# A change to a kernel

A Trainium2 kernel in Tile. Each change is traced through the code before it is run; then its result is given, and at the end why.

## The inputs

The reference program's inputs, by name, type and shape:

~~~text
x: float32 [2, 1024, 256]
ctx_1024: float32 [2, 77, 256]
mask_BxSxS2_ik1: int32 [2, 1024, 77]
L0_attn_Wq: float32 [256, 256]
L0_attn_Wk: float32 [256, 256]
L0_attn_Wv: float32 [256, 256]
L0_attn_rel_table: float32 [511, 16]
L0_attn_gamma: float32 [256]
L0_attn_beta: float32 [256]
L0_xattn_Wq: float32 [16, 256, 16]
L0_xattn_Wk: float32 [16, 256, 16]
L0_xattn_Wv: float32 [16, 256, 16]
L0_xattn_Wu: float32 [256, 256]
L0_xattn_bu: float32 [256]
L0_ffn_W1: float32 [8, 256, 1024]
L0_ffn_b1: float32 [8, 1024]
L0_ffn_W2: float32 [8, 1024, 256]
L0_ffn_b2: float32 [8, 256]
L0_ffn_gate_W: float32 [256, 8]
L0_ffn_shared_W: float32 [256, 256]
L0_ffn_shared_b: float32 [256]
L0_ffn_gamma: float32 [256]
L0_ffn_beta: float32 [256]
~~~

## The kernel

This version passes the check below.

~~~python
from contextlib import ExitStack
import concourse.bass as bass
import concourse.tile as tile
from concourse import mybir
from concourse.masks import make_identity
from concourse._compat import with_exitstack
F32 = mybir.dt.float32
I32 = mybir.dt.int32
AF = mybir.ActivationFunctionType
ALU = mybir.AluOpType
AX = mybir.AxisListType
P = 128
B = 2
S = 1024
D = 256
H = 16
DH = 16
N = B * S
NT = N // P
QT = S // P
NG = 4
T2 = 77
E = 8
HID = 1024
NH = HID // P
LAG = 10
TS = 256
NTE = (2 * N + E * (TS - 1)) // TS
NS = NTE * TS // P
FLAT = 510
M_TAB = 1016
@with_exitstack
def decoder_kernel(
    ctx: ExitStack,
    tc: tile.TileContext,
    x: bass.AP,
    context: bass.AP,
    mask: bass.AP,
    a_wq: bass.AP,
    a_wk: bass.AP,
    a_wv: bass.AP,
    a_relT: bass.AP,
    a_gamma: bass.AP,
    a_beta: bass.AP,
    c_wq: bass.AP,
    c_wk: bass.AP,
    c_wv: bass.AP,
    c_wu: bass.AP,
    c_bu: bass.AP,
    f_w1: bass.AP,
    f_b1: bass.AP,
    f_w2: bass.AP,
    f_b2: bass.AP,
    f_gate: bass.AP,
    f_sw: bass.AP,
    f_sb: bass.AP,
    f_gamma: bass.AP,
    f_beta: bass.AP,
    out: bass.AP,
):
    nc = tc.nc
    const = ctx.enter_context(tc.tile_pool(name="const", bufs=1))
    small = ctx.enter_context(tc.tile_pool(name="small", bufs=4))
    work = ctx.enter_context(tc.tile_pool(name="work", bufs=2))
    psum = ExitStack()
    ctx.enter_context(psum)
    def banks(name, bufs):
        return psum.enter_context(tc.tile_pool(name=name, bufs=bufs, space=bass.MemoryType.PSUM))
    ring = banks("ring", 8)
    def one(name):
        return ring.tile([P, 512], F32, tag="one", name=name)
    flip = [0]
    def evacuate(dst, src):
        flip[0] ^= 1
        if flip[0]:
            nc.vector.tensor_copy(dst, src)
        else:
            nc.scalar.copy(dst, src)
    dram = ctx.enter_context(tc.tile_pool(name="dram", bufs=1, space=bass.MemoryType.DRAM))
    xnd = dram.tile([N, D], F32, name="xnd")
    pairs = dram.tile([2 * N, D], F32, name="pairs")
    xs = const.tile([P, NT, D], F32, name="xs")
    xf = x.rearrange("b s d -> (b s) d")
    outf = out.rearrange("b s d -> (b s) d")
    def load_x(c):
        nc.sync.dma_start(
            out=xs[:, 4 * c : 4 * c + 4, :],
            in_=xf[512 * c : 512 * c + 512, :].rearrange("(t p) d -> p t d", p=P),
        )
    def load_rows(src, name, cols, pool=const):
        t = pool.tile([P, 2, cols], F32, name=name)
        nc.scalar.dma_start(out=t, in_=src.rearrange("(kc p) f -> p kc f", p=P))
        return t
    def load_bcast(src, name):
        t = const.tile([P, D], F32, name=name)
        nc.sync.dma_start(out=t, in_=src.rearrange("(o d) -> o d", o=1).to_broadcast([P, D]))
        return t
    def load_heads(src, name, pool, eng):
        t = pool.tile([P, 2, H, DH], F32, name=name)
        for kc in range(2):
            eng.dma_start(
                out=t[:, kc, :, :], in_=src[:, kc * P : (kc + 1) * P, :].rearrange("h p k -> p h k")
            )
        return t.rearrange("p kc h k -> p kc (h k)")
    ident = const.tile([P, P], F32, name="ident")
    nhalf = const.tile([P, NT], F32, name="nhalf")
    xnT = const.tile([P, 2, N], F32, name="xnT")
    keep = ExitStack()
    kp = keep.enter_context(tc.tile_pool(name="keep", bufs=1))
    bias_o = kp.tile([P, B, QT, D], F32, name="bias_o")
    att = ExitStack()
    at1 = att.enter_context(tc.tile_pool(name="at1", bufs=1))
    at2 = att.enter_context(tc.tile_pool(name="at2", bufs=2))
    first = ExitStack()
    fst = first.enter_context(tc.tile_pool(name="fst", bufs=1))
    def norm_scale(mv, n, eps):
        r = small.tile([P, NT], F32, tag="rstd", name="rstd")
        nc.vector.tensor_scalar(r[:, :n], mv[:, :, 1], eps, None, ALU.add)
        nc.gpsimd.tensor_tensor(r[:, :n], r[:, :n], nhalf[:, :n], ALU.pow)
        return r
    def stats(src, n):
        st = small.tile([P, NT, 6], F32, tag="bnst", name="bnst")
        mv = small.tile([P, NT, 2], F32, tag="bnmv", name="bnmv")
        for t in range(n):
            nc.vector.bn_stats(st[:, t, :], src[:, t, :])
            nc.vector.bn_aggr(mv[:, t, :], st[:, t, :])
        return mv[:, :n, :]
    def scales(c, live=None):
        mv = stats(xs[:, 4 * c : 4 * c + 4, :], 4)
        r = norm_scale(mv, 4, 1e-5)
        if live is not None:
            nc.vector.tensor_tensor(r[:, :4], r[:, :4], live, ALU.mult)
        return mv, r
    def scaled(c, mv, r):
        xn = work.tile([P, 4, D], F32, tag="xn", name="xn")
        for t in range(4):
            nc.vector.tensor_scalar(
                xn[:, t, :],
                xs[:, 4 * c + t, :],
                mv[:, t, 0:1],
                r[:, t : t + 1],
                ALU.subtract,
                ALU.mult,
            )
        return xn
    def normalized(c, live=None):
        return scaled(c, *scales(c, live))
    def transposed(xn, dst):
        pt = big("pxT")
        for kc in range(2):
            for t in range(4):
                nc.tensor.transpose(
                    pt[:, kc, t * P : (t + 1) * P], xn[:, t, kc * P : (kc + 1) * P], ident
                )
        evacuate(dst, pt)
    def add_rows(c, row):
        src = xs[:, 4 * c : 4 * c + 4, :]
        nc.gpsimd.tensor_tensor(src, src, row.unsqueeze(1).to_broadcast([P, 4, D]), ALU.add)
    def affine_residual(o, dst, c, gamma, eps):
        mv = stats(o, 4)
        r = norm_scale(mv, 4, eps)
        for t in range(4):
            nc.vector.scalar_tensor_tensor(
                o[:, t, :], o[:, t, :], mv[:, t, 0:1], gamma, ALU.subtract, ALU.mult
            )
        for t in range(4):
            nc.vector.scalar_tensor_tensor(
                dst[:, t, :], o[:, t, :], r[:, t : t + 1], xs[:, 4 * c + t, :], ALU.mult, ALU.add
            )
    tab = at1.tile([P, M_TAB], F32, name="tab")
    flat_of = at1.tile([P, 1], F32, name="flat_of")
    vaug = at1.tile([P, QT, H, 32, B], F32, name="vaug")
    own, extra, use = (
        [const.tile([P, 1], F32, name=f"{n}{i}") for i in range(2)] for n in ("own", "extra", "use")
    )
    shifts = [at1.tile([P, 4, NG, 32], F32, name=f"shift{i}") for i in range(2)]
    vx = const.tile([P, B, H, 2, DH], F32, name="vx")
    hsel = const.tile([P, 4], F32, name="hsel")
    wqk, raws = {}, {}
    ordered = tc.manual_schedule(
        engines={nc.tensor.engine, nc.vector.engine, nc.scalar.engine, nc.gpsimd.engine}
    )
    ordered.__enter__()
    make_identity(nc, ident)
    nc.gpsimd.memset(nhalf, -0.5)
    load_x(0)
    for name, src in (("wk", a_wk), ("wq", a_wq)):
        raws[name] = load_rows(src, f"{name}raw", D, fst)
    load_x(1)
    cx = fst.tile([P, B, D], F32, name="cx")
    for b in range(B):
        nc.sync.dma_start(out=cx[:T2, b, :], in_=context[b])
    cwk = load_heads(c_wk, "cwk", fst, nc.scalar)
    load_x(2)
    cwv = load_heads(c_wv, "cwv", fst, nc.scalar)
    wv = load_rows(a_wv, "wv", D, fst)
    load_x(3)
    for a in range(8):
        nc.sync.dma_start(out=flat_of[16 * a : 16 * a + 16, :], in_=a_relT[:, FLAT : FLAT + 1])
    mk = fst.tile([P, NT, T2], I32, name="mk")
    nc.sync.dma_start(out=mk, in_=mask.rearrange("b (t p) k -> p (b t) k", p=P))
    beta_a = load_bcast(a_beta, "beta_a")
    nc.vector.memset(vaug[:, : QT // 2], 0.0)
    nc.gpsimd.memset(vaug[:, QT // 2 :], 0.0)
    nc.gpsimd.memset(vaug.rearrange("p k h r b -> p (k h) r b")[:, :, DH, :], 1.0)
    i32 = ident.rearrange("p (g r) -> p g r", r=32)
    for i in range(2):
        nc.vector.tensor_reduce(own[i], i32[:, :, DH * i : DH * i + DH], AX.XY, ALU.add)
        nc.vector.tensor_reduce(extra[i], i32[:, :, DH * (1 - i)], AX.X, ALU.add)
        nc.vector.tensor_tensor(use[i], own[i], extra[i], ALU.add)
    nc.vector.tensor_reduce(
        hsel, ident.rearrange("p (a j r) -> p j a r", a=2, j=4), AX.XY, ALU.add
    )
    nc.vector.tensor_scalar(hsel, hsel, 0.25, None, ALU.mult)
    for name, raw in raws.items():
        w = at1.tile([P, 2, 2, 4, 2, DH], F32, name=f"{name}2")
        for G in range(2):
            for kc in range(2):
                nc.scalar.copy(
                    w[:, kc, G],
                    raw[:, kc, P * G : P * G + P].rearrange("p (i h d) -> p h i d", i=2, h=4),
                )
        wqk[name] = w.rearrange("p kc g h i d -> p kc (g h i d)")
    def rest_of_loads():
        nc.vector.tensor_copy(tab[:, FLAT - 7 :], flat_of.to_broadcast([P, M_TAB - FLAT + 7]))
        for a in range(8):
            nc.sync.dma_start(
                out=tab[16 * a : 16 * a + 16, : FLAT + 1 - a], in_=a_relT[:, a : FLAT + 1]
            )
        for m in shifts:
            nc.gpsimd.memset(m, 0.0)
        nc.gpsimd.memset(vx, 0.0)
    gamma_a = load_bcast(a_gamma, "gamma_a")
    bu = load_bcast(c_bu, "bu")
    fgw = const.tile([P, 2, E], F32, name="fgw")
    nc.sync.dma_start(out=fgw, in_=f_gate.rearrange("(kc p) f -> p kc f", p=P))
    cwq = load_heads(c_wq, "cwq", const, nc.sync)
    cwu = const.tile([P, 2, D], F32, name="cwu")
    nc.sync.dma_start(out=cwu, in_=c_wu.rearrange("(kc p) f -> p kc f", p=P))
    tokens = {}
    def measure_tokens(c):
        tokens[c] = scales(c)
    def scale_tokens(c):
        tokens[c] = scaled(c, *tokens[c])
    def turn_tokens(c):
        xn = tokens.pop(c)
        for kc in range(2):
            pt = one("pxT")
            for t in range(4):
                nc.tensor.transpose(
                    pt[:, t * P : (t + 1) * P], xn[:, t, kc * P : (kc + 1) * P], ident
                )
            dst = xnT[:, kc, 512 * c : 512 * c + 512]
            if kc == 0 and c < 2:
                nc.vector.tensor_copy(dst, pt)
            else:
                nc.scalar.copy(dst, pt)
    def values(c, u):
        b, k0 = c // 2, 4 * (c % 2) + 2 * u
        pv = one("pv").rearrange("p (t f) -> p t f", f=D)
        for t in range(2):
            tt = 4 * c + 2 * u + t
            for kc in range(2):
                nc.tensor.matmul(
                    pv[:, t, :],
                    lhsT=xnT[:, kc, tt * P : (tt + 1) * P],
                    rhs=wv[:, kc, :],
                    start=(kc == 0),
                    stop=(kc == 1),
                )
        nc.scalar.copy(
            vaug[:, k0 : k0 + 2, :, 0:DH, b], pv.rearrange("p t (h d) -> p t h d", h=H)
        )
    vsum = at1.tile([P, H, DH, B], F32, name="vsum")
    def add_values():
        nc.gpsimd.tensor_tensor(vsum, vaug[:, 0, :, 0:DH, :], vaug[:, 1, :, 0:DH, :], ALU.add)
        for kt in range(2, QT):
            nc.gpsimd.tensor_tensor(vsum, vsum, vaug[:, kt, :, 0:DH, :], ALU.add)
    def flat_bias():
        pf = one("pflat")
        nc.tensor.matmul(
            pf,
            lhsT=tab[:, FLAT : FLAT + P],
            rhs=vsum.rearrange("p h d b -> p (h d b)"),
            start=True,
            stop=True,
        )
        pf = pf.rearrange("p (h d b) -> p h d b", b=B, d=DH)
        for g in range(NG):
            if 960 - 64 * (4 * g + 3) >= FLAT:
                for b in range(B):
                    nc.scalar.copy(
                        bias_o[:, b, :, 64 * g : 64 * g + 64].rearrange(
                            "p t (h d) -> p t h d", h=4
                        ),
                        pf[:, 4 * g : 4 * g + 4, :, b].unsqueeze(1).to_broadcast([P, QT, 4, DH]),
                    )
    bTs = {}
    def bias_half(g, half):
        if half == 0:
            bTs[g] = at1.tile([P, S], F32, tag="bT", name=f"bT{g}")
        bq = bTs[g].rearrange("p (qd qm) -> p qd qm", qm=16)
        flat = 960 - 64 * (4 * g + 3) + 512 * half >= FLAT
        pb = one("pb")
        for kt in range(QT):
            for hh in range(4):
                h = 4 * g + hh
                m0 = FLAT if flat else 8 * kt + 960 - 64 * h + 512 * half
                nc.tensor.matmul(
                    pb[32 * hh : 32 * hh + 32, : 1 if flat else 512],
                    lhsT=vaug[:, kt, h, 0:DH, :].rearrange("p d b -> p (d b)"),
                    rhs=tab[:, m0 : m0 + (1 if flat else 512)],
                    start=(kt == 0),
                    stop=(kt == QT - 1),
                )
        src = (
            pb[:, 0:1].unsqueeze(2).to_broadcast([P, 64, 8])
            if flat
            else pb.rearrange("p (m r) -> p r m", r=64)[:, ::-1, :]
        )
        nc.scalar.copy(bq[:, :, 8 * half : 8 * half + 8], src)
    def bias_turn(g, u):
        pbt = one("pbt").rearrange("p (t f) -> p t f", f=P)
        for t in range(4):
            nc.tensor.transpose(
                pbt[:, t, :], bTs[g][:, (4 * u + t) * P : (4 * u + t + 1) * P], ident
            )
        pbt = pbt.rearrange("p t (h d b) -> p t h d b", h=4, b=B)
        for b in range(B):
            nc.scalar.copy(
                bias_o[:, b, 4 * u : 4 * u + 4, 64 * g : 64 * g + 64].rearrange(
                    "p t (h d) -> p t h d", h=4
                ),
                pbt[:, :, :, :, b],
            )
    mb = const.tile([P, NT, T2], F32, name="mb")
    live = const.tile([P, NT], F32, name="live")
    cxT = fst.tile([P, 2, B, T2], F32, name="cxT")
    kbd = const.tile([P, 2, B, 4, T2], F32, name="kbd")
    def context_turn():
        pc = one("pc").rearrange("p (kc f) -> p kc f", kc=2)
        for kc in range(2):
            for b in range(B):
                nc.tensor.transpose(
                    pc[:, kc, b * T2 : (b + 1) * T2],
                    cx[:T2, b, kc * P : (kc + 1) * P],
                    ident[:T2, :T2],
                )
        nc.scalar.copy(cxT.rearrange("p kc b t -> p kc (b t)"), pc[:, :, : B * T2])
    def context_keys(G):
        pk = one("pk")
        for kc in range(2):
            nc.tensor.matmul(
                pk[:, : B * T2],
                lhsT=cwk[:, kc, P * G : P * G + P],
                rhs=cxT[:, kc, :, :].rearrange("p b t -> p (b t)"),
                start=(kc == 0),
                stop=(kc == 1),
            )
        for j in range(4):
            nc.scalar.mul(
                kbd[:, G, :, j, :],
                pk[:, : B * T2].rearrange("p (b t) -> p b t", b=B),
                hsel[:, j : j + 1],
            )
    def context_values(b):
        pv = one("pcv")
        for kc in range(2):
            nc.tensor.matmul(
                pv[:T2, :D],
                lhsT=cxT[:, kc, b, :],
                rhs=cwv[:, kc, :],
                start=(kc == 0),
                stop=(kc == 1),
            )
        for i in range(2):
            nc.scalar.copy(
                vx[:T2, b, i::2, i, :],
                pv[:T2, :D].rearrange("p (h i d) -> p i h d", i=2, d=DH)[:, i, :, :],
            )
    def mask_bias():
        nc.vector.tensor_scalar(mb, mk, 0, -1000000000.0, ALU.is_equal, ALU.mult)
        nc.vector.tensor_reduce(live, mb, AX.X, ALU.max)
        nc.vector.tensor_scalar(live, live, 0.0, None, ALU.is_ge)
    halves = [(b, g, qb) for b in range(B) for g in range(NG) for qb in range(2)]
    units = {}
    outs = {}
    def project(w, name, j):
        b, G = w // 2, w % 2
        cols = slice(512 * j, 512 * j + 512)
        pp = one("pp")
        for kc in range(2):
            nc.tensor.matmul(
                pp,
                lhsT=wqk[name][:, kc, P * G : P * G + P],
                rhs=xnT[:, kc, b * S + 512 * j : b * S + 512 * j + 512],
                start=(kc == 0),
                stop=(kc == 1),
            )
        if name == "wq":
            if j == 0:
                units[w, "q"] = at2.tile([P, S], F32, tag="qc", name=f"qc{w}")
            nc.scalar.copy(units[w, "q"][:, cols], pp)
            return
        for i in range(2):
            if j == 0:
                units[w, "k", i] = at2.tile([P, S], F32, tag=f"kT{i}", name=f"kT{i}_{w}")
            nc.vector.tensor_scalar(
                units[w, "k", i][:, cols], pp, own[i][:, 0:1], extra[i][:, 0:1], ALU.mult, ALU.add
            )
    pieces = [("wk", 0), ("wq", 0), ("wk", 1), ("wq", 1)]
    largest = {}
    def stream_a(n, hh):
        h, r = n // 8, n % 8
        b, g, qb = halves[h]
        if h not in largest:
            largest[h] = at2.tile([P, 4, 4, 2], F32, tag="mx", name=f"mx{h}", bufs=3)
        qt, kh = r // 2, r % 2
        s = one("sA")
        r0, q0 = 32 * hh, 512 * qb + P * qt
        nc.tensor.matmul(
            s,
            lhsT=units[h // 4, "q"][r0 : r0 + 32, q0 : q0 + P],
            rhs=units[h // 4, "k", g % 2][r0 : r0 + 32, 512 * kh : 512 * kh + 512],
            start=True,
            stop=True,
        )
        nc.vector.tensor_reduce(
            largest[h][:, qt, hh : hh + 1, kh], s, AX.X, ALU.max
        )
    shifted = {}
    def shift_queries(h):
        b, g, qb = halves[h]
        i = g % 2
        shift = shifts[i]
        nc.vector.tensor_reduce(
            shift[:, :, :, DH * (1 - i)], largest.pop(h), AX.X, ALU.max, negate=True
        )
        qh = at2.tile([P, 512], F32, tag="qB", name=f"qB{h}")
        pm = one("pm")
        for t in range(4):
            nc.tensor.transpose(
                pm[:, P * t : P * t + P], shift[:, t, :, :].rearrange("p h r -> p (h r)"), ident
            )
        nc.vector.scalar_tensor_tensor(
            qh,
            units[h // 4, "q"][:, 512 * qb : 512 * qb + 512],
            use[i][:, 0:1],
            pm,
            ALU.mult,
            ALU.add,
        )
        shifted[h] = qh
    powers = {}
    def stream_b(m, hh):
        h, kt = m // 8, m % 8
        b, g, qb = halves[h]
        r0 = 32 * hh
        s = one("sB")
        nc.tensor.matmul(
            s,
            lhsT=units[h // 4, "k", g % 2][r0 : r0 + 32, kt * P : (kt + 1) * P],
            rhs=shifted[h][r0 : r0 + 32, :],
            start=True,
            stop=True,
        )
        powers[m, hh] = atp.tile([P, 512], F32, tag="pt", name="pt")
        nc.scalar.activation(powers[m, hh], s, AF.Exp, scale=1.0 / 16.0)
    sums = {}
    def times_v(m):
        h, kt = m // 8, m % 8
        b, g, qb = halves[h]
        av = one("av")
        for hh in range(4):
            nc.tensor.matmul(
                av[32 * hh : 32 * hh + 32, :],
                lhsT=vaug[:, kt, 4 * g + hh, :, b],
                rhs=powers.pop((m, hh)),
                start=True,
                stop=True,
            )
        if kt == 0:
            sums[h] = atp.tile([P, 512], F32, tag="avs", name=f"avs{h}", bufs=2)
            nc.scalar.copy(sums[h], av)
            return
        part = atp.tile([P, 512], F32, tag="part", name=f"part{m}", bufs=3)
        nc.scalar.copy(part, av)
        nc.gpsimd.tensor_tensor(sums[h], sums[h], part, ALU.add)
    def collect(h):
        b, g, qb = halves[h]
        if (b, qb) not in outs:
            outs[b, qb] = kp.tile([P, 4, D], F32, tag="o", name=f"o{b}{qb}", bufs=2)
        o, avs = outs[b, qb], sums.pop(h)
        rs = small.tile([P, 4, 4], F32, tag="rs", name="rs")
        po = one("po").rearrange("p (t f) -> p t f", f=P)
        for t in range(4):
            nc.tensor.transpose(po[:, t, :], avs[:, t * P : (t + 1) * P], ident)
        po = po.rearrange("p t (h r) -> p t h r", r=32)
        nc.vector.reciprocal(rs, po[:, :, :, DH])
        nc.vector.tensor_tensor(
            o[:, :, 64 * g : 64 * g + 64].rearrange("p t (h d) -> p t h d", h=4),
            po[:, :, :, 0:DH],
            rs.unsqueeze(3).to_broadcast([P, 4, 4, DH]),
            ALU.mult,
        )
        og = o[:, :, 64 * g : 64 * g + 64]
        nc.gpsimd.tensor_tensor(
            og, og, bias_o[:, b, 4 * qb : 4 * qb + 4, 64 * g : 64 * g + 64], ALU.add
        )
        if g == NG - 1:
            c = 2 * b + qb
            affine_residual(o, xs[:, 4 * c : 4 * c + 4, :], c, gamma_a, 1e-3)
    steps = 8 * len(halves)
    turns = [("a", 0), ("b", 1), ("a", 2), ("b", 3), ("b", 0), ("a", 1), ("b", 2), ("a", 3)]
    between = {
        0: [lambda: values(0, 0)],
        1: [lambda: values(0, 1), lambda: measure_tokens(2)],
        2: [lambda: values(1, 0), lambda: scale_tokens(2), lambda: turn_tokens(2)],
        3: [lambda: values(1, 1), lambda: measure_tokens(3)],
        4: [lambda: values(2, 0), lambda: scale_tokens(3), lambda: turn_tokens(3)],
        5: [lambda: values(2, 1)],
        6: [lambda: values(3, 0)],
        7: [lambda: values(3, 1), add_values],
        16: [flat_bias],
        20: [lambda: bias_half(2, 0)],
        22: [lambda: bias_half(2, 1)],
        24: [lambda: bias_turn(2, 0), lambda: bias_turn(2, 1)],
        26: [lambda: bias_half(3, 0)],
        28: [lambda: bias_half(3, 1)],
        30: [lambda: bias_turn(3, 0), lambda: bias_turn(3, 1)],
    }
    between.update({40 + 4 * c: [lambda c=c: add_rows(c, beta_a)] for c in range(4)})
    measure_tokens(0)
    scale_tokens(0)
    turn_tokens(0)
    measure_tokens(1)
    scale_tokens(1)
    project(0, "wk", 0)
    project(0, "wq", 0)
    turn_tokens(1)
    project(0, "wk", 1)
    project(0, "wq", 1)
    rest_of_loads()
    mask_bias()
    context_turn()
    for G in range(2):
        context_keys(G)
    for b in range(B):
        context_values(b)
    for n in range(steps + LAG + 4):
        m = n - LAG
        w, r = n // 32, n % 32
        for job in between.get(n, []):
            job()
        if n == 9:
            first.close()
            atp = att.enter_context(tc.tile_pool(name="atp", bufs=12))
        if w + 1 < 2 * B and r in range(12, 28, 4):
            project(w + 1, *pieces[(r - 12) // 4])
        if n % 8 == 1 and 8 < n < steps + 8:
            shift_queries(n // 8 - 1)
        for stream, hh in turns:
            if stream == "a" and n < steps:
                stream_a(n, hh)
            if stream == "b" and 0 <= m < steps:
                stream_b(m, hh)
        if 1 <= m <= steps:
            times_v(m - 1)
        if m % 8 == 3 and 0 < m < steps + 8 and m // 8 >= 1:
            collect(m // 8 - 1)
    ordered.__exit__(None, None, None)
    att.close()
    psum.close()
    ps2, ps1 = banks("ps2", 3), banks("ps1", 2)
    def big(name):
        return ps2.tile([P, 2, 512], F32, tag="big", name=name)
    def one(name):
        return ps1.tile([P, 512], F32, tag="one", name=name)
    logits = const.tile([P, NT, E], F32, name="logits")
    with tc.tile_pool(name="cr2", bufs=2) as cr2:
        qxs, probs, PTs = {}, {}, {}
        def queries(c):
            cols = slice(512 * c, 512 * c + 512)
            transposed(normalized(c, live[:, 4 * c : 4 * c + 4]), xnT[:, :, cols])
            add_rows(c, bu)
            qxs[c] = cr2.tile([P, 2, 512], F32, tag="qx", name=f"qx{c}")
            pq = big("pq")
            for G in range(2):
                for kc in range(2):
                    nc.tensor.matmul(
                        pq[:, G, :],
                        lhsT=cwq[:, kc, P * G : P * G + P],
                        rhs=xnT[:, kc, cols],
                        start=(kc == 0),
                        stop=(kc == 1),
                    )
            nc.scalar.copy(qxs[c], pq)
        def scores(i):
            c, t = i // 4, i % 4
            b = c // 2
            st = cr2.tile([P, H, T2], F32, tag="st", name=f"st{i}", bufs=4)
            off = mb[:, i, :].unsqueeze(1).unsqueeze(1).to_broadcast([P, 2, 4, T2])
            for G in range(2):
                s = big("sC")
                for f in range(2):
                    nc.tensor.matmul(
                        s[:, f, : 4 * T2],
                        lhsT=qxs[c][64 * f : 64 * f + 64, G, P * t : P * t + P],
                        rhs=kbd[64 * f : 64 * f + 64, G, b, :, :].rearrange("p j t -> p (j t)"),
                        start=True,
                        stop=True,
                    )
                nc.vector.tensor_tensor(
                    st[:, 8 * G : 8 * G + 8, :].rearrange("p (f j) t -> p f j t", f=2),
                    s[:, :, : 4 * T2].rearrange("p f (j t) -> p f j t", t=T2),
                    off,
                    ALU.add,
                )
            cm = small.tile([P, H], F32, tag="cm", name="cm")
            nc.vector.tensor_reduce(cm, st, AX.X, ALU.max)
            nc.gpsimd.tensor_tensor(
                st, st, cm.unsqueeze(2).to_broadcast([P, H, T2]), ALU.subtract
            )
            nc.scalar.activation(st, st, AF.Exp)
            cs = small.tile([P, H], F32, tag="cs", name="cs")
            nc.vector.tensor_reduce(cs, st, AX.X, ALU.add)
            nc.vector.reciprocal(cs, cs)
            nc.gpsimd.tensor_tensor(st, st, cs.unsqueeze(2).to_broadcast([P, H, T2]), ALU.mult)
            probs[i] = st
        def turn(i):
            c, t = i // 4, i % 4
            if t == 0:
                PTs[c] = cr2.tile([P, H, 512], F32, tag="PT", name=f"PT{c}")
            st = probs.pop(i)
            for G in range(2):
                pp = big("ppT").rearrange("p a (h f) -> p (a h) f", f=P)
                for h in range(8):
                    nc.tensor.transpose(pp[:T2, h, :], st[:, 8 * G + h, :], ident)
                nc.scalar.copy(
                    PTs[c][:T2, 8 * G : 8 * G + 8, P * t : P * t + P], pp[:T2, :, :]
                )
        def attend(c):
            b = c // 2
            PT = PTs.pop(c)
            oT = cr2.tile([P, 2, 512], F32, tag="oT", name=f"oT{c}")
            for G in range(2):
                po = one("pco")
                for i in range(2):
                    for r in range(4):
                        h = 8 * G + 2 * r + i
                        nc.tensor.matmul(
                            po[32 * r : 32 * r + 32, :],
                            lhsT=vx[:T2, b, h, :, :].rearrange("p i d -> p (i d)"),
                            rhs=PT[:T2, h, :],
                            start=(i == 0),
                            stop=(i == 1),
                        )
                nc.scalar.copy(oT[:, G, :], po)
            for u in range(2):
                pu = one("pu").rearrange("p (t f) -> p t f", f=D)
                for t in range(2):
                    for G in range(2):
                        nc.tensor.matmul(
                            pu[:, t, :],
                            lhsT=oT[:, G, P * (2 * u + t) : P * (2 * u + t) + P],
                            rhs=cwu[:, G, :],
                            start=(G == 0),
                            stop=(G == 1),
                        )
                x2 = xs[:, 4 * c + 2 * u : 4 * c + 2 * u + 2, :]
                nc.vector.tensor_tensor(x2, x2, pu, ALU.add)
        def gate(c):
            xn = normalized(c)
            nc.sync.dma_start(
                out=xnd[512 * c : 512 * c + 512, :].rearrange("(t p) d -> p t d", p=P), in_=xn
            )
            transposed(xn, xnT[:, :, 512 * c : 512 * c + 512])
            pg = one("pg")
            for t in range(4):
                for kc in range(2):
                    nc.tensor.matmul(
                        pg[:, E * t : E * t + E],
                        lhsT=xnT[:, kc, (4 * c + t) * P : (4 * c + t + 1) * P],
                        rhs=fgw[:, kc, :],
                        start=(kc == 0),
                        stop=(kc == 1),
                    )
            nc.vector.tensor_copy(
                logits[:, 4 * c : 4 * c + 4, :],
                pg[:, : 4 * E].rearrange("p (t e) -> p t e", e=E),
            )
        with tc.manual_schedule(engines={nc.tensor.engine}):
            queries(0)
            for i in range(NT + 7):
                if i < NT:
                    scores(i)
                if 0 <= i - 2 < NT:
                    turn(i - 2)
                if i % 4 == 1 and i + 3 < NT:
                    queries(i // 4 + 1)
                if i % 4 == 3 and i > 3:
                    attend(i // 4 - 1)
                if i % 4 == 2 and i > 6:
                    gate(i // 4 - 2)
    keep.close()
    wmoe = ctx.enter_context(tc.tile_pool(name="wmoe", bufs=3))
    with tc.tile_pool(name="ff1", bufs=1) as ff1, ExitStack() as later:
        srt = ExitStack()
        fs = srt.enter_context(tc.tile_pool(name="fs", bufs=1))
        fsw = load_rows(f_sw, "fsw", D)
        fsb = load_bcast(f_sb, "fsb")
        gamma_f = load_bcast(f_gamma, "gamma_f")
        beta_f = load_bcast(f_beta, "beta_f")
        for c in range(4):
            add_rows(c, beta_f)
        b2 = ff1.tile([E, D], F32, name="b2")
        nc.scalar.dma_start(out=b2, in_=f_b2)
        b1 = ff1.tile([E * NH, P], F32, name="b1")
        nc.scalar.dma_start(out=b1, in_=f_b1.rearrange("e (hc p) -> (e hc) p", p=P))
        b1T = ff1.tile([P, E * NH], F32, name="b1T")
        pb1 = one("pb1")
        nc.tensor.transpose(pb1[:, : E * NH], b1, ident[: E * NH, : E * NH])
        nc.vector.tensor_copy(b1T, pb1[:, : E * NH])
        rank = ff1.tile([P, E], F32, name="rank")
        for e in range(E):
            nc.gpsimd.memset(rank[:, e : e + 1], float(E - e))
        def counted(name, pattern, base, mult, shape):
            i = ff1.tile(shape, I32, name=f"{name}_i")
            nc.gpsimd.iota(i, pattern=pattern, base=base, channel_multiplier=mult)
            f = ff1.tile(shape, F32, name=name)
            nc.gpsimd.tensor_copy(f, i)
            return f
        iota_p = counted("iota_p", [[1, P]], 0, 0, [P, P])
        iota_e = counted("iota_e", [[1, E]], 0, 0, [P, E])
        thresh = counted("thresh", [[TS, E]], 0, 0, [P, E])
        pair_no = counted("pair_no", [[N, 2], [P, NT]], 1, 1, [P, 2, NT])
        ones = ff1.tile([P, P], F32, name="ones")
        nc.gpsimd.memset(ones, 1.0)
        before = ff1.tile([P, P], F32, name="before")
        nc.gpsimd.affine_select(
            out=before, in_=ones, compare_op=ALU.is_gt, fill=0.0, base=0,
            pattern=[[1, P]], channel_multiplier=-1,
        )
        shape = [P, NT, E]
        def gt(name):
            return ff1.tile(shape, F32, name=name)
        def g1(name):
            return ff1.tile([P, NT], F32, name=name)
        def over(v):
            return v.unsqueeze(2).to_broadcast(shape)
        pr, cand = gt("pr"), gt("cand")
        lm = g1("lm")
        nc.vector.tensor_reduce(lm, logits, AX.X, ALU.max)
        nc.vector.tensor_tensor(pr, logits, over(lm), ALU.subtract)
        nc.scalar.activation(pr, pr, AF.Exp)
        nc.vector.tensor_reduce(lm, pr, AX.X, ALU.add)
        nc.vector.reciprocal(lm, lm)
        nc.vector.tensor_tensor(pr, pr, over(lm), ALU.mult)
        hots = ff1.tile([P, 2, NT, E], F32, name="hots")
        tops = ff1.tile([P, 2, NT], F32, name="tops")
        for i in range(2):
            best, hot = g1(f"best{i}"), hots[:, i, :, :]
            nc.vector.tensor_reduce(tops[:, i, :], pr, AX.X, ALU.max)
            nc.vector.tensor_tensor(cand, pr, over(tops[:, i, :]), ALU.is_equal)
            nc.vector.tensor_tensor(
                cand, cand, rank.unsqueeze(1).to_broadcast(shape), ALU.mult
            )
            nc.vector.tensor_reduce(best, cand, AX.X, ALU.max)
            nc.vector.tensor_tensor(hot, cand, over(best), ALU.is_equal)
            if i == 0:
                nc.vector.tensor_scalar(cand, hot, 2.0, None, ALU.mult)
                nc.vector.tensor_tensor(pr, pr, cand, ALU.subtract)
        acca = ff1.tile([P, NT + 9, E], F32, name="acca")
        accb = ff1.tile([P, NT + 9, E], F32, name="accb")
        nc.gpsimd.memset(acca, 0.0)
        nc.gpsimd.memset(accb, 0.0)
        taken = ff1.tile(shape, F32, name="taken")
        nc.vector.tensor_tensor(taken, hots[:, 0], hots[:, 1], ALU.add)
        nc.vector.tensor_copy(acca[:, 9:, :], taken)
        src, dst = acca, accb
        for s in (1, 2, 4, 8):
            nc.vector.tensor_tensor(
                dst[:, 8 : 8 + NT, :], src[:, 8 : 8 + NT, :], src[:, 8 - s : 8 - s + NT, :], ALU.add
            )
            src, dst = dst, src
        earlier = src[:, 8 : 8 + NT, :]
        total = ff1.tile([P, E], F32, name="total")
        nc.vector.tensor_tensor(total, earlier[:, NT - 1, :], taken[:, NT - 1, :], ALU.add)
        prk = one("prk")
        prk3 = prk[:, : NT * E].rearrange("p (t e) -> p t e", e=E)
        nc.tensor.matmul(prk[:, : NT * E], lhsT=before, rhs=taken.rearrange("p t e -> p (t e)"), start=True, stop=False)
        nc.tensor.matmul(prk[:, : NT * E], lhsT=ones, rhs=earlier.rearrange("p t e -> p (t e)"), start=False, stop=True)
        pcn = one("pcn")
        nc.tensor.matmul(pcn[:, :E], lhsT=ones, rhs=total, start=True, stop=True)
        fill8 = ff1.tile([P, E, E], F32, name="fill8")
        nc.vector.tensor_tensor(
            fill8,
            pcn[:, :E].unsqueeze(2).to_broadcast([P, E, E]),
            thresh.unsqueeze(1).to_broadcast([P, E, E]),
            ALU.is_gt,
        )
        nta = ff1.tile([P, 4 + E], F32, name="nta")
        ntb = ff1.tile([P, 4 + E], F32, name="ntb")
        ntile = ff1.tile([P, E], F32, name="ntile")
        nc.gpsimd.memset(nta, 0.0)
        nc.gpsimd.memset(ntb, 0.0)
        nc.vector.tensor_reduce(ntile, fill8, AX.X, ALU.add)
        nc.vector.tensor_copy(nta[:, 4:], ntile)
        src, dst = nta, ntb
        for s in (1, 2, 4):
            nc.vector.tensor_tensor(dst[:, 4:], src[:, 4:], src[:, 4 - s : 4 - s + E], ALU.add)
            src, dst = dst, src
        ends = src[:, 4:]
        first = ff1.tile([P, E], F32, name="first")
        nc.vector.tensor_tensor(first, ends, ntile, ALU.subtract)
        nc.vector.tensor_scalar(first, first, float(TS), None, ALU.mult)
        where = gt("where")
        nc.vector.tensor_tensor(where, prk3, first.unsqueeze(1).to_broadcast(shape), ALU.add)
        sel = ff1.tile([P, 2, NT, E], F32, name="sel")
        nc.vector.tensor_tensor(
            sel, hots, where.unsqueeze(1).to_broadcast([P, 2, NT, E]), ALU.mult
        )
        slot = ff1.tile([P, 2, NT], F32, name="slot")
        nc.vector.tensor_reduce(slot, sel, AX.X, ALU.add)
        slot_i = ff1.tile([P, 2, NT], I32, name="slot_i")
        part_i = ff1.tile([P, 2, 2, NT], I32, name="part_i")
        part = ff1.tile([P, 2, 2, NT], F32, name="part")
        nc.vector.tensor_copy(slot_i, slot)
        nc.vector.tensor_scalar(part_i[:, 0], slot_i, P - 1, None, ALU.bitwise_and)
        nc.vector.tensor_scalar(part_i[:, 1], slot_i, 7, None, ALU.logical_shift_right)
        nc.vector.tensor_copy(part, part_i)
        nc.vector.tensor_tensor(lm, tops[:, 0, :], tops[:, 1, :], ALU.add)
        nc.vector.reciprocal(lm, lm)
        nc.vector.tensor_tensor(
            tops, tops, lm.unsqueeze(1).to_broadcast([P, 2, NT]), ALU.mult
        )
        hi_hot = fs.tile([P, 2 * NT, NS], F32, name="hi_hot")
        given = fs.tile([P, 2 * NT, 2, NS], F32, name="given")
        lo_hot = fs.tile([P, 2 * NT, P], F32, name="lo_hot")
        flat = [P, 2 * NT, NS]
        nc.vector.tensor_tensor(
            hi_hot,
            part[:, 1].rearrange("p c t -> p (c t)").unsqueeze(2).to_broadcast(flat),
            iota_p[:, :NS].unsqueeze(1).to_broadcast(flat),
            ALU.is_equal,
        )
        nc.gpsimd.tensor_tensor(
            given[:, :, 0, :],
            hi_hot,
            pair_no.rearrange("p c t -> p (c t)").unsqueeze(2).to_broadcast(flat),
            ALU.mult,
        )
        nc.vector.tensor_tensor(
            given[:, :, 1, :],
            hi_hot,
            tops.rearrange("p c t -> p (c t)").unsqueeze(2).to_broadcast(flat),
            ALU.mult,
        )
        for q in range(4):
            nc.vector.tensor_tensor(
                lo_hot[:, 8 * q : 8 * q + 8, :],
                part[:, 0]
                .rearrange("p c t -> p (c t)")[:, 8 * q : 8 * q + 8]
                .unsqueeze(2)
                .to_broadcast([P, 8, P]),
                iota_p.unsqueeze(1).to_broadcast([P, 8, P]),
                ALU.is_equal,
            )
        pinv = one("pinv")
        for j in range(2 * NT):
            nc.tensor.matmul(
                pinv[:, : 2 * NS],
                lhsT=lo_hot[:, j, :],
                rhs=given[:, j, :, :].rearrange("p a s -> p (a s)"),
                start=(j == 0),
                stop=(j == 2 * NT - 1),
            )
        pair = ff1.tile([P, NS], F32, name="pair")
        nc.vector.tensor_scalar(
            pair, pinv[:, :NS], 0.0, float(2 * N + 1), ALU.is_equal, ALU.mult
        )
        nc.vector.scalar_tensor_tensor(
            pair, pair, -1.0, pinv[:, :NS], ALU.add, ALU.add
        )
        to_row = ff1.tile([P, NS], I32, name="to_row")
        from_row = ff1.tile([P, NS], I32, name="from_row")
        nc.vector.tensor_copy(to_row, pair)
        nc.vector.tensor_scalar(from_row, to_row, N - 1, None, ALU.bitwise_and)
        by = ff1.tile([P, NS], F32, name="by")
        nc.vector.tensor_copy(by, pinv[:, NS : 2 * NS])
        past = fs.tile([P, NTE, E], F32, name="past")
        nc.vector.tensor_tensor(
            past,
            ends.unsqueeze(1).to_broadcast([P, NTE, E]),
            iota_p[:, :NTE].unsqueeze(2).to_broadcast([P, NTE, E]),
            ALU.is_le,
        )
        owner = ff1.tile([P, NTE], F32, name="owner")
        nc.vector.tensor_reduce(owner, past, AX.X, ALU.add)
        nc.vector.tensor_scalar(owner, owner, float(E - 1), None, ALU.min)
        owner_i = ff1.tile([P, NTE], I32, name="owner_i")
        nc.vector.tensor_copy(owner_i, owner)
        nc.vector.tensor_tensor(
            past,
            owner.unsqueeze(2).to_broadcast([P, NTE, E]),
            iota_e.unsqueeze(1).to_broadcast([P, NTE, E]),
            ALU.is_equal,
        )
        b1x = fs.tile([P, NTE, NH, E], F32, name="b1x")
        nc.vector.tensor_tensor(
            b1x,
            past.unsqueeze(2).to_broadcast([P, NTE, NH, E]),
            b1T.rearrange("p (e h) -> p h e", e=E).unsqueeze(1).to_broadcast([P, NTE, NH, E]),
            ALU.mult,
        )
        b1s = ff1.tile([P, NTE, NH], F32, name="b1s")
        nc.vector.tensor_reduce(b1s, b1x, AX.X, ALU.add)
        comb = gt("comb")
        nc.vector.tensor_tensor(
            sel, hots, tops.unsqueeze(3).to_broadcast([P, 2, NT, E]), ALU.mult
        )
        nc.vector.tensor_tensor(comb, sel[:, 0], sel[:, 1], ALU.add)
        acc = ff1.tile([P, NT, D], F32, name="acc")
        def shared(c):
            psh = big("psh").rearrange("p a (t f) -> p (a t) f", f=D)
            for t in range(4):
                tt = 4 * c + t
                for kc in range(2):
                    nc.tensor.matmul(
                        psh[:, t, :],
                        lhsT=xnT[:, kc, tt * P : (tt + 1) * P],
                        rhs=fsw[:, kc, :],
                        start=(kc == 0),
                        stop=(kc == 1),
                    )
            a4 = acc[:, 4 * c : 4 * c + 4, :]
            nc.vector.tensor_tensor(
                a4, psh, fsb.unsqueeze(1).to_broadcast([P, 4, D]), ALU.add
            )
            nc.scalar.activation(a4, a4, AF.Gelu)
        def biases(c):
            a4 = acc[:, 4 * c : 4 * c + 4, :]
            pct = one("pct").rearrange("p (t f) -> p t f", f=P)
            for t in range(4):
                nc.tensor.matmul(
                    pct[:E, t, :], lhsT=comb[:, 4 * c + t, :], rhs=ident, start=True, stop=True
                )
            cT = ff1.tile([E, 4, P], F32, tag="cT", name="cT", bufs=2)
            nc.vector.tensor_copy(cT, pct[:E, :, :])
            pb2 = big("pb2").rearrange("p a (t f) -> p (a t) f", f=D)
            for t in range(4):
                nc.tensor.matmul(pb2[:, t, :], lhsT=cT[:, t, :], rhs=b2, start=True, stop=True)
            nc.vector.scalar_tensor_tensor(a4, a4, 0.5, pb2, ALU.mult, ALU.add)
        for c in range(4):
            shared(c)
            biases(c)
        srt.close()
        ff2 = later.enter_context(tc.tile_pool(name="ff2", bufs=2))
        def fetch(i):
            e = nc.sync.value_load(owner_i[0:1, i : i + 1], min_val=0, max_val=E - 1)
            w1 = wmoe.tile([P, 2, HID], F32, tag="w1", name=f"w1_{i}")
            nc.sync.dma_start(
                out=w1, in_=f_w1[bass.ds(e, 1)].rearrange("o (kc p) f -> p (o kc) f", p=P)
            )
            w2 = wmoe.tile([P, NH, D], F32, tag="w2", name=f"w2_{i}")
            nc.sync.dma_start(
                out=w2, in_=f_w2[bass.ds(e, 1)].rearrange("o (hc p) f -> p (o hc) f", p=P)
            )
            xg = ff2.tile([P, 2, D], F32, tag="xg", name=f"xg_{i}", bufs=3)
            for s in range(2):
                nc.gpsimd.indirect_dma_start(
                    out=xg[:, s, :],
                    out_offset=None,
                    in_=xnd[:, :],
                    in_offset=bass.IndirectOffsetOnAxis(
                        ap=from_row[:, 2 * i + s : 2 * i + s + 1], axis=0
                    ),
                )
            return w1, w2, xg
        def first_layer(i, w1, xg):
            px = one("px").rearrange("p (kc f) -> p kc f", kc=2)
            for kc in range(2):
                for s in range(2):
                    nc.tensor.transpose(
                        px[:, kc, s * P : (s + 1) * P], xg[:, s, kc * P : (kc + 1) * P], ident
                    )
            xgT = ff2.tile([P, 2, TS], F32, tag="xgT", name=f"xgT_{i}")
            nc.vector.tensor_copy(xgT, px)
            hT = ff2.tile([P, NH, TS], F32, tag="hT", name=f"hT_{i}")
            for q in range(2):
                ph = big("ph").rearrange("p a (h f) -> p (a h) f", f=TS)
                for j in range(4):
                    hc = 4 * q + j
                    for kc in range(2):
                        nc.tensor.matmul(
                            ph[:, j, :],
                            lhsT=w1[:, kc, hc * P : (hc + 1) * P],
                            rhs=xgT[:, kc, :],
                            start=(kc == 0),
                            stop=(kc == 1),
                        )
                    nc.scalar.activation(
                        hT[:, hc, :], ph[:, j, :], AF.Gelu, bias=b1s[:, i, hc : hc + 1]
                    )
            return hT
        def second_layer(i, w2, hT):
            po = one("po2").rearrange("p (s f) -> p s f", s=2)
            y = ff2.tile([P, 2, D], F32, tag="y", name=f"y_{i}")
            for s in range(2):
                for hc in range(NH):
                    nc.tensor.matmul(
                        po[:, s, :],
                        lhsT=hT[:, hc, s * P : (s + 1) * P],
                        rhs=w2[:, hc, :],
                        start=(hc == 0),
                        stop=(hc == NH - 1),
                    )
            for s in range(2):
                k = 2 * i + s
                nc.vector.tensor_scalar(y[:, s, :], po[:, s, :], by[:, k : k + 1], None, ALU.mult)
            for s in range(2):
                k = 2 * i + s
                nc.gpsimd.indirect_dma_start(
                    out=pairs[:, :],
                    out_offset=bass.IndirectOffsetOnAxis(ap=to_row[:, k : k + 1], axis=0),
                    in_=y[:, s, :],
                    in_offset=None,
                    bounds_check=2 * N - 1,
                    oob_is_err=False,
                )
        got = {0: fetch(0), 1: fetch(1)}
        behind = None
        for i in range(NTE):
            w1, w2, xg = got.pop(i)
            hT = first_layer(i, w1, xg)
            if i + 2 < NTE:
                got[i + 2] = fetch(i + 2)
            if behind is not None:
                second_layer(*behind)
            behind = (i, w2, hT)
        second_layer(*behind)
        for c in range(4):
            a4 = acc[:, 4 * c : 4 * c + 4, :]
            for i in range(2):
                r0 = N * i + 512 * c
                yt = ff2.tile([P, 4, D], F32, tag="yt", name=f"yt_{c}{i}", bufs=4)
                nc.sync.dma_start(
                    out=yt, in_=pairs[r0 : r0 + 512, :].rearrange("(t p) d -> p t d", p=P)
                )
                nc.vector.tensor_tensor(a4, a4, yt, ALU.add)
            affine_residual(a4, a4, c, gamma_f, 1e-5)
            nc.sync.dma_start(
                out=outf[512 * c : 512 * c + 512, :].rearrange("(t p) d -> p t d", p=P), in_=a4
            )
_INS = [
    "x", "ctx_1024", "mask_BxSxS2_ik1", "L0_attn_Wq", "L0_attn_Wk", "L0_attn_Wv",
    "L0_attn_rel_table", "L0_attn_gamma", "L0_attn_beta", "L0_xattn_Wq", "L0_xattn_Wk",
    "L0_xattn_Wv", "L0_xattn_Wu", "L0_xattn_bu", "L0_ffn_W1", "L0_ffn_b1", "L0_ffn_W2",
    "L0_ffn_b2", "L0_ffn_gate_W", "L0_ffn_shared_W", "L0_ffn_shared_b", "L0_ffn_gamma",
    "L0_ffn_beta",
]
def kernel(**inputs):
    import numpy as _np
    import concourse.bacc as _bacc
    import concourse.tile as _tile
    from concourse import mybir as _mybir
    from concourse.bass_utils import run_bass_kernel_spmd as _run
    nc = _bacc.Bacc("TRN2", target_bir_lowering=False, num_devices=1)
    arrays, args = {}, []
    for name in _INS:
        a = _np.asarray(inputs[name])
        if name == "L0_attn_rel_table":
            a = a.T
        a = _np.ascontiguousarray(a)
        arrays[f"in_{name}_dram"] = a
        args.append(
            nc.dram_tensor(
                f"in_{name}_dram", a.shape, _mybir.dt.from_np(a.dtype), kind="ExternalInput"
            ).ap()
        )
    args.append(nc.dram_tensor("out_0_dram", (B, S, D), F32, kind="ExternalOutput").ap())
    with _tile.TileContext(nc) as tc:
        decoder_kernel(tc, *args)
    r = _run(nc, [arrays], core_ids=[0])
    return r.results[0]["out_0_dram"]
~~~

## The check

Each version is built for the chip and then run in the instruction-level simulator with its race detector on. The run must end, and the outputs must be finite and agree with the reference within bounds. A version can fail by a data race, a semaphore race, a deadlock, NaN or inf, wrong values, a read of memory that it has not written, or a refusal by the build. The simulator fills memory that was never written with NaN and refuses most reads of bytes that still belong to an earlier tile. Tile gives a tile its slot at its first write; tiles of one tag take their slots in the order in which the code first writes them, while other ready work may be reordered; a deadlock over slots is found when the kernel is built. The race detector takes semaphore waits and drains, with what follows from them, as order. Queue order serves between TensorE's matmuls and transposes, except in the row-tile case below; on another engine it does not order a compute instruction's write after an earlier compute instruction's read, whatever the distance. It also counts as data races, when nothing orders them, two engines on one PSUM bank and 32-partition quadrant, reads included; two matmuls from different row tiles of one tiling mode into one bank and quadrant; and two Pool instructions in which different Q7 cores both read or both write the same 16 partitions, the cores being counted from each operand's start partition. A wait on an engine's compute instruction covers its earlier compute instructions. Most reads of SBUF or PSUM bytes last written under another tensor's name are refused, padding included.

## Change 1, to the kernel above

~~~diff
--- before.py
+++ after.py
@@ -27,6 +27,7 @@
 TS = 256
 NTE = (2 * N + E * (TS - 1)) // TS
 NS = NTE * TS // P
+FULL = 2 * N // TS
 FLAT = 510
 M_TAB = 1016
 @with_exitstack
@@ -898,6 +899,8 @@
         owner = ff1.tile([P, NTE], F32, name="owner")
         nc.vector.tensor_reduce(owner, past, AX.X, ALU.add)
         nc.vector.tensor_scalar(owner, owner, float(E - 1), None, ALU.min)
+        count_i = ff1.tile([P, 1], I32, name="count_i")
+        nc.vector.tensor_copy(count_i, ends[:, E - 1 : E])
         owner_i = ff1.tile([P, NTE], I32, name="owner_i")
         nc.vector.tensor_copy(owner_i, owner)
         nc.vector.tensor_tensor(
@@ -1028,17 +1031,29 @@
                     bounds_check=2 * N - 1,
                     oob_is_err=False,
                 )
+        def tiles(todo, last, got, behind):
+            for i in range(*todo):
+                w1, w2, xg = got.pop(i)
+                hT = first_layer(i, w1, xg)
+                if i + 2 < last:
+                    got[i + 2] = fetch(i + 2)
+                if behind is not None:
+                    second_layer(*behind)
+                behind = (i, w2, hT)
+            return behind
         got = {0: fetch(0), 1: fetch(1)}
-        behind = None
-        for i in range(NTE):
-            w1, w2, xg = got.pop(i)
-            hT = first_layer(i, w1, xg)
-            if i + 2 < NTE:
-                got[i + 2] = fetch(i + 2)
-            if behind is not None:
-                second_layer(*behind)
-            behind = (i, w2, hT)
-        second_layer(*behind)
+        behind = tiles((0, FULL), FULL + 2, got, None)
+        count = nc.values_load(count_i[0:1, 0:1], min_val=FULL, max_val=NTE)
+        def rest(upto):
+            second_layer(*tiles((FULL, upto), upto, dict(got), behind))
+        with ExitStack() as otherwise:
+            for upto in range(FULL + 2, NTE + 1):
+                if upto == NTE:
+                    rest(upto)
+                else:
+                    with tc.If(count <= upto) as cmp:
+                        rest(upto)
+                    otherwise.enter_context(cmp.Else())
         for c in range(4):
             a4 = acc[:, 4 * c : 4 * c + 4, :]
             for i in range(2):
~~~

### Trace

1. The diff, hunk by hunk.
- Hunk 1 adds `FULL = 2 * N // TS` = 4096 // 256 = 16. `NTE` = (4096 + 8·255) // 256 = 6136 // 256 = 23, and `NS` = 46.
- Hunk 2 adds the SBUF tile `count_i` ([P, 1], I32, pool `ff1`), written by VectorE from `ends[:, 7:8]`.
- Hunk 3 wraps the expert loop in `tiles`, runs tiles 0..15 unconditionally, loads `count` from `count_i[0:1, 0:1]`, and puts tiles 16 onward in a cascade of `tc.If`/`Else` blocks for `upto` = 18..23. It touches tags `w1`, `w2` (`wmoe`, bufs=3), `xg` (bufs=3), `xgT`, `hT`, `y` (bufs=2), PSUM tags `one` (2 slots) and `big` (3 slots), and DRAM `pairs`.

2. `count_i`. The scan starts with `src, dst = nta, ntb` and swaps three times, so `ends = ntb[:, 4:]`. It is fully written by the s = 4 step before the copy. The fp32 to int32 VectorE copy has the same form as `owner_i`, SBUF to SBUF with 4-byte elements. Its VectorE neighbours are the `min` on `owner` and the copy into `owner_i`, and neither touches `count_i`. `pcn` is `ones.T @ total`, so every partition holds the same count, and partition 0 is enough. Growth is one padded slot.

3. Can `count` leave [16, 23]? `ntile[e]` counts thresholds 0, 256, …, 1792 that the expert's total exceeds, which is ceil(total/256) up to 2048. An expert is taken at most once per token, because `pr` drops by 2 at the first choice, so its total is at most 2048. The totals sum to 4096, so the sum of ceilings is at least 16 and at most 6136 // 256 = 23. The bounds given to `values_load` hold.

4. The unconditional part, `tiles((0, 16), 18, got, None)`.
- i = 0: pops 0, `first_layer(0)`, `fetch(2)`, no second layer.
- i = 1: `first_layer(1)`, `fetch(3)`, `second_layer(0)`.
- i = 8: `first_layer(8)`, `fetch(10)`, `second_layer(7)`.
- i = 15: `first_layer(15)`, 17 < 18 so `fetch(17)`, `second_layer(14)`.

It returns `behind = (15, w2_15, hT_15)`, and `got` holds 16 and 17.

5. Does the `w2` ring hold outside the blocks? At i = 1 the order of writing is `w2_3` before `second_layer(0)`, while `w2_0`, `w2_1` and `w2_2` fill the three slots. So `w2_3` waits for `second_layer(0)`, which reads `hT_0`, `w2_0`, `by` and `to_row`. It is free to run, since no `manual_schedule` covers this part. The same holds at i = 15: `w2_17` takes the slot of `w2_14` once `second_layer(14)` has read it, and that call stands before the first `If`. No cycle arises here.

6. What is live when the cascade begins.
- `w1`: 16 and 17, one slot free.
- `w2`: 15, 16 and 17, all three slots.
- `xg`: 16 and 17, one slot free.
- `hT`: 15, one slot free.
- `y`, `xgT` and the PSUM tags: free.

All readers of these seven tiles sit inside the blocks.

7. Values in each branch. `rest(18)` runs i = 16, 17 with no fetch (18 < 18 and 19 < 18 fail), calls `second_layer(15)` and `second_layer(16)`, then the outer `second_layer(17)`. It covers counts 16, 17 and 18. `rest(19)` adds `fetch(18)` at i = 16 and ends on `second_layer(18)`. `rest(23)` fetches 18..22 and ends on tile 22. `dict(got)` gives each branch its own copy, and `behind` in `rest` is the outer tuple, never rebound. Tiles at or above `count` hold only empty slots, whose `to_row` is 4097 − 1 + 0 = 4096, above `bounds_check` 4095. Skipping them loses no row, and all 4096 rows of `pairs` are written by tiles below `count`. `Else` follows each `If` directly through `otherwise.enter_context`. The arithmetic is sound in every branch.

8. Slots in `rest(18)`. New tiles are `xgT_16`, `xgT_17`, `hT_16`, `hT_17`, and `y_15..17`. `hT_16` takes the free slot. Where does `hT_17` go? The slots hold `hT_15` and `hT_16`. `hT_16` is read by `second_layer(16)`, written in the code after `first_layer(17)`, but that call does not depend on `hT_17` except through tag order on `one`. That order is `px`(16), `po2`(15), `px`(17), `po2`(16). `px`(17) is freed by the copy into `xgT_17`, so `po2`(16) gets a slot, reads `hT_16` and frees it for `hT_17`. The `big` tiles `ph` of tile 17 wait in a different pool. This branch can be scheduled even with `hT_15` held.

9. Slots in `rest(19)`, the first `Else`. At i = 16, `fetch(18)` writes `w1_18` and `xg_18` into the free slots of their tags. `w2_18` finds `w2_15`, `w2_16` and `w2_17` in all three slots. When is `w2_15` released? A tile is released after all its accessors. `w2_15` was first written outside the cascade, and its readers are `second_layer(*behind)` in all six branches: `rest(18)` up to `rest(23)`. The readers traced in `rest(20)..rest(23)` lie in later blocks, and a conditional block is scheduled as a discrete unit with no interleaving across its edge. The release of `w2_15` therefore cannot fall inside the block of `rest(19)`. `w2_16` and `w2_17` are read in every branch as well, in `second_layer(16)` and `second_layer(17)`. So `w2_18` has no slot inside its block, `second_layer(18)` in that block needs it, and the block cannot end. The Trainium skill does not say, for tiles that share a tag, whether releases are made per branch for a tile born outside. On the printed lines the three slots stay taken.

10. The other tags under the same rule. `w1` and `xg` have one free slot, so `w1_19` in `rest(20)` waits for `first_layer(18)` to free `w1_18`. That is slow but not a cycle. Only `w2` has no free slot at all.

11. After the cascade. The loads of `yt` read `pairs`, a DRAM tile that Tile tracks, after the scatters in whichever branch ran. `acc` is untouched by the change. SBUF does not grow beyond `count_i`, because tags share slots.

12. Weighing. Steps 2, 3 and 7 find no wrong value and no unwritten read. Step 9 finds a slot shortage on tag `w2` that depends on neither data nor schedule, since every branch is traced at build time: three slots are held by tiles read in all branches, and `w2_18` needs a fourth inside the `count <= 19` block. A refusal by the builder of tiles shared across branches is possible, and so is a per-branch release that would let the version pass. The forecast is a deadlock over slots, found when the kernel is built.

Verdict before the run: it deadlocks (chance of passing: 27 in 100).

### Result

The version deadlocked.

~~~text
DeadlockException: Deadlock detected!
Tile w2_18_8483 (needed by I-8484, InstDMACopy from kernel.py::969) is waiting for a slot of tag 'w2' of pool 'wmoe' (bufs=3); all of that tag's slots are held by w2_15_8081, w2_16_8161, w2_17_8241.
If the tiles on a line above must be live at the same time, raise bufs= for their tag or give some of them another tag.
  line 1097, in kernel: with _tile.TileContext(nc) as tc:
~~~

## Trying a fix

Step 9 found this: `w2_18` of `rest(19)` needs a fourth slot beside `w2_15`, `w2_16` and `w2_17`, with `bufs=3`. One way is to have one slot free before the cascade. Running `second_layer(15)` ahead of it frees that slot without more SBUF; each branch then starts with `behind` as `None`.

~~~diff
--- before.py
+++ after.py
@@ -1043,8 +1043,8 @@
             return behind
         got = {0: fetch(0), 1: fetch(1)}
-        behind = tiles((0, FULL), FULL + 2, got, None)
+        second_layer(*tiles((0, FULL), FULL + 2, got, None))
         count = nc.values_load(count_i[0:1, 0:1], min_val=FULL, max_val=NTE)
         def rest(upto):
-            second_layer(*tiles((FULL, upto), upto, dict(got), behind))
+            second_layer(*tiles((FULL, upto), upto, dict(got), None))
         with ExitStack() as otherwise:
             for upto in range(FULL + 2, NTE + 1):
~~~

Only tiles 16 and 17 of `w1`, `w2` and `xg` now cross the blocks, so each tag keeps one rotating slot. `w2_19` waits for `second_layer(18)`, which needs `w1_19` and `xg_19` at most through the order of tag `one`, and both are freed by `first_layer(18)`. No `hT` tile crosses. Space is unchanged. The remaining risk is the handling of shared tiles or of dependencies over the nested branches, which the deadlock may have hidden. Chance of passing: 77 in 100.

The patched version passed the check.

The run confirms that the cascade builds and passes once `w2` enters it with one slot free; the patched version was not run on a chip. The patch cures the fault for the check and keeps the branches. It gives up the overlap of `second_layer(15)` with `first_layer(16)`. In "both are freed by `first_layer(18)`", what is freed is the slots of `w1_18` and `xg_18`. A fourth `w2` slot, 8 KiB more per partition, is another place to mend; it was not run.

## Why change 1 failed

A tile is released after all its accessors, and a conditional block is scheduled as a discrete unit. A tile written before the cascade and read in every branch therefore keeps its slot while a later branch still reads it. In the original kernel the loop was straight-line, so `second_layer(i - 1)` released `w2_{i-1}` for the fetch of tile i + 2.

On a chip. The build stops while the instructions are being ordered, so no program exists and nothing reaches a chip.

The trace in hindsight. The forecast was right, by the right cause. Step 9 decided it. It rested on a guess about releases across branches, which the result settles for these three tiles: none was released inside the block of `rest(19)`.

Step 6 miscounts in "these seven tiles": two `w1`, three `w2`, two `xg` and one `hT` are eight; nothing rests on it. Step 8 holds, and the message names no wait in `rest(18)`. Step 10 holds for `w1` and `xg`: the patched version leaves their tags as they were, with tiles 16 and 17 held and one slot free, and it passed.

When a pipelined loop is cut by `tc.If`/`Else` branches, count per tag, as held in every branch, the last one included, the tiles written before the cascade that any branch reads; if they fill `bufs`, a new tile of that tag inside a branch deadlocks.
